# Graph network layers: masked attention, mean aggregation, hypergraph block and similarity aggregation

A Trainium2 kernel in raw Bass, and a series of changes to it. Each change is traced through the code, then its result is given.

The kernel works through 16 groups of 512 tokens, each held as four tiles of 128 partitions. Work is cut into named steps in `SCHEDULE`, whose streams N, A, B and C stand for different groups in flight, and `run` walks every compute engine through that one list in the same order. SP loads inputs and stores results, ACT and DVE move PSUM results to SBUF with activations, reductions and normalisation, Pool takes part of the elementwise work, and PE forms the fp32 products that go through `product` from three matmuls per operand pair, on high and low parts. Eight PSUM banks are handed over by `full` semaphores and read-out counters. Other ordering between engines comes from explicit semaphores; for the work repeated per group, `count` derives their thresholds from the group number and the increments per group in `PER`.

## The inputs

The reference program's inputs, by name, type and shape:

~~~text
x: float32 [128, 64, 256]
adj: float32 [128, 64, 64]
nodemask: bool [128, 64]
L0_gnn_W_qkv: float32 [256, 1536]
L0_gnn_W_out: float32 [512, 256]
L0_gnn_b_out: float32 [256]
L1_gnn_W: float32 [256, 512]
L2_gnn_W1: float32 [512, 256]
L2_gnn_b1: float32 [512]
L2_gnn_gamma: float32 [512]
L2_gnn_beta: float32 [512]
L2_gnn_W2: float32 [256, 512]
L2_gnn_b2: float32 [256]
L3_gnn_Wqk: float32 [256, 256]
L3_gnn_bqk: float32 [256]
L3_gnn_Wl: float32 [256, 256]
L3_gnn_bl: float32 [256]
L3_gnn_Wr: float32 [256, 256]
L3_gnn_Wd: float32 [256, 1]
L3_gnn_bd: float32 [256]
~~~

## The kernel

This version passes the check below. Parts that the changes do not touch are left out, as marked.

~~~python
from contextlib import ExitStack
import concourse.bass as bass
from concourse import mybir
ALU = mybir.AluOpType
ACT = mybir.ActivationFunctionType
AX = mybir.AxisListType
F32 = mybir.dt.float32
F32R = mybir.dt.float32r
BF16 = mybir.dt.bfloat16
U8 = mybir.dt.uint8
P = 128
N = 64
D = 256
B = 128
H = 8
DH = 64
HID = 512
T = 4
GRP = B * N // (T * P)
TOK = T * P
C = D // P
HP = H // 2
HC = HID // P
NBIAS = HID + 3 * D
EPS_LN = 1e-5
MIX = 0.33
BIG = 2.0 ** 120
SCHEDULE = [
    ("B", "turn1", 0), ("B", "turn1", 1), ("A", "k", 1), ("B", "graph_a", 0), ("C", "scale3", 0), ("A", "k", 2),
    ("B", "graph_b", 0), ("B", "graph_m", 0), ("A", "mask", 0), ("A", "k", 3), ("B", "agg", 0), ("B", "agg", 1),
    ("B", "graph_c", 0), ("A", "mixmat", 0), ("A", "score", 0), ("A", "shift", 0), ("B", "graph_d", 0),
    ("A", "shift", 1), ("B", "mean", 0), ("B", "mean", 1), ("A", "v", 0), ("B", "scale1", 0), ("A", "v", 1), ("A", "v", 2),
    ("B", "spread", 0), ("B", "spread", 1), ("A", "v", 3), ("A", "soft", 0), ("B", "up", 0), ("A", "soft", 1), ("B", "up", 1),
    ("B", "up", 2), ("B", "up", 3), ("A", "score", 1),
    ("B", "turn_h", 0), ("B", "turn_h", 1), ("B", "turn_h", 2), ("B", "turn_h", 3), ("B", "gate", 0),
    ("A", "shift", 2), ("A", "shift", 3),
    ("N", "split", 0), ("A", "turnp", 0), ("A", "turnp", 1), ("B", "down", 0), ("A", "soft", 2), ("B", "down", 1),
    ("A", "soft", 3), ("A", "pv", 0), ("B", "hyper", 0), ("A", "pv", 1), ("B", "hyper", 1),
    ("N", "split_low", 0), ("B", "gated", 0), ("A", "turnp", 2), ("A", "turnp", 3), ("B", "gated", 1),
    ("A", "out0", 0), ("A", "pv", 2), ("A", "pv", 3), ("A", "scale0", 0), ("B", "turn3", 0), ("B", "turn3", 1),
    ("A", "out0", 1), ("B", "qk", 0), ("B", "qk", 1), ("A", "scale0", 1),
    ("N", "q", 0), ("B", "sim", 0), ("N", "q", 1), ("N", "q", 2), ("B", "turn_s", 0), ("N", "q", 3), ("B", "agg3", 0),
    ("B", "agg3", 1), ("N", "k", 0), ("B", "out3", 0), ("B", "out3", 1),
]
FILLS = {"graph_a": ["ht"], "graph_b": ["cnt"], "graph_c": ["sym"], "graph_m": ["meanT"], "graph_d": ["gT"],
         "score": ["s_even", "s_odd"], "turnp": ["pT"], "pv": ["oT"],
         "split": [], "split_low": [], "mask": [], "shift": [], "soft": [], "gate": [],
         "gated": [], "scale0": [], "scale1": [], "scale3": []}
BANK = {}
PER_BANK = [0] * 8
_turn = {True: 0, False: 4}
_order = []
# ... lines 53 to 62 left out
BEFORE = {}
# ... lines 64 to 66 left out
READ_OUT = {
    "mixmat": "mm_ready", "q": "q_ready", "k": "k_ready", "v": "v_ready", "pT": "pT_ready", "oT": "oT_lo",
    "out0": "sum0_ready", "turn1": "turn1_lo", "agg": "agg_lo", "mean": "sum1_ready", "ht": "ht_ready",
    "cnt": "dsafe", "sym": "g_ready", "meanT": "meanT_ready", "gT": "gT_ready", "spread": "spread_lo",
    "up": "relu_ready", "turn_h": "hT_lo", "down": "down_ready", "hyper": "sum2_ready", "turn3": "turn3_lo",
    "qk": "qk_tanh", "sim": "sim_ready", "turn_s": "sT_ready", "agg3": "agg3_lo", "out3": "sum3_ready",
}
PER = {
    "xT_in": 32, "x_in": 16, "adjA_in": 16, "adjB_in": 32, "mask_in": 16, "out_done": 32, "xT_hi": 2, "xT_lo": 2, "mask_rows": 2,
    "xb_ready": 1, "expA_ready": 1, "mm_ready": 1, "mix_sum": 1, "mix_ready": 1,
    "q_ready": 4, "k_ready": 4, "v_ready": 4,
    "max_ready": 4, "shift_ready": 4, "exp_ready": 4, "sum_ready": 4, "rsum_ready": 8, "prob_ready": 4,
    "attn_ready": 4, "pT_ready": 4, "oT_hi": 4, "oT_lo": 4,
    "sum0_ready": 2, "stats0": 4, "mv0": 4, "var0": 2, "rstd0": 2, "x1_ready": 2,
    "turn1_hi": 2, "turn1_lo": 2, "agg_hi": 2, "agg_lo": 2,
    "edge_ready": 1, "deg_ready": 1, "degmax": 1, "rdeg_ready": 1, "meanA_ready": 1, "ht_ready": 1,
    "cntmax": 1, "be_ready": 1, "bht_ready": 1, "dsign": 2, "dsafe": 1, "drec": 1, "dn_ready": 1,
    "g_ready": 1, "meanT_ready": 1, "gT_ready": 1,
    "sum1_ready": 2, "stats1": 4, "mv1": 4, "var1": 2, "rstd1": 2, "x2_ready": 2,
    "spread_hi": 2, "spread_lo": 2, "relu_ready": 4, "stats_h": 4, "mv_h": 4, "var_h": 4, "rstd_h": 4, "h_ready": 4,
    "hT_hi": 4, "hT_lo": 4, "down_ready": 2,
# ... lines 88 to 92 left out
def graph_layers(nc, x, x_t, adj, adj_row0, mask_rows, wqkv, w_out, b_out, w_mean_t, w1_t, b1, gamma_c, beta_c, w2_t, b2,
                 wqk_t, bqk_c, wl_t, bl, wr_t, wd_r, bd_r, ident_c, ones3_c, mrow_c, out):
    with ExitStack() as ctx:
        def sb(name, shape, dt=F32):
            return ctx.enter_context(nc.sbuf_tensor(name, shape, dt))
        def split(name, shape):
            return [sb(name + "_hi", shape, F32R), sb(name + "_lo", shape, F32R)]
        def part(pair, *at):
            return [p[at] for p in pair]
# ... lines 102 to 132 left out
        expA = sb("expA", [P, T, N])
        mm01 = sb("mm01", [P, T, N])
        mix = sb("mix", [P, T, N])
        qT = sb("qT", [P, HP, TOK])
        kT = sb("kT", [P, HP, TOK])
        v = sb("v", [P, T, 2, HP, DH])
        prob = sb("prob", [P, T, HP, 2, N])
        smax = sb("smax", [P, T, 2 * HP])
        ssum = sb("ssum", [P, T, 2 * HP])
        ssc = sb("ssc", [P, T, 2 * HP])
        srec = sb("srec", [P, T, 2 * HP])
        pT = sb("pT", [P, 2, HP, P])
        oT = split("oT", [P, HP, 2 * P])
        adjB = sb("adjB", [P, T, P])
        edge = sb("edge", [P, T, P], BF16)
        deg = sb("deg", [P, T])
        degm = sb("degm", [P, T])
        rdeg = sb("rdeg", [P, T])
        meanA = sb("meanA", [P, T, P])
# ... lines 152 to 186 left out
        def lent(ap, n, m):
            return ap.rearrange("p (c n) -> p c n", n=m)[:, 0:n, :]
        def flat(ap):
            return ap.rearrange("p t n -> p (t n)")
        raw_q, raw_k, raw_v = r[:, 0:2, :], r[:, 2:4, :], lent(flat(xl[1][:, :, :]), C, HID)
        raw_o, raw_m, raw_1 = xl[2][:, :, :], yw[:, :, :], lent(flat(xl[0][:, :, :]), C, HID)
        raw_2, raw_lr = lent(flat(raw_q), HC, D), lent(flat(raw_k), HC, D)
        raw_qk = lent(flat(hT0[:, :, :]), C, D)
        b1row, b2row = flat(bhT[0:1, :, :]), flat(meanA[0:1, :, :])
        trow = flat(meanT[0:1, :, :])[:, 0:D]
        rem = [flat(gmat[0:1, :, :]), flat(gT[0:1, :, :])]
        bank = [ctx.enter_context(nc.psum_tensor(f"bank{i}", [P, 512], F32)) for i in range(8)]
        SEM = {n: ctx.enter_context(nc.semaphore(n)) for n in PER}
        full = [ctx.enter_context(nc.semaphore(f"bank{i}_full")) for i in range(8)]
        weights_in = ctx.enter_context(nc.semaphore("weights_in"))
        qkv_in = [ctx.enter_context(nc.semaphore(f"{n}_weights_in")) for n in "qkv"]
        bias_in = ctx.enter_context(nc.semaphore("bias_in"))
        t_full = ctx.enter_context(nc.semaphore("t_full"))
        t_ready = ctx.enter_context(nc.semaphore("t_ready"))
        bias_ready = ctx.enter_context(nc.semaphore("bias_ready"))
        weights_ready = ctx.enter_context(nc.semaphore("weights_ready"))
        early_in = ctx.enter_context(nc.semaphore("early_in"))
        zero_ready = ctx.enter_context(nc.semaphore("zero_ready"))
        parted = ctx.enter_context(nc.semaphore("parted"))
        setup_dve = ctx.enter_context(nc.semaphore("setup_dve"))
        def count(sem, g, k, back=0):
            n = g * PER[sem] + (k - back * PER[sem])
            return (zero_ready, 4) if isinstance(n, int) and n <= 0 else (SEM[sem], n)
        def apart(eng, g):
            if not isinstance(g, int):
                eng.sem_inc(parted, 1)
        def unit(k):
            return prob[:, k - k % 2:k - k % 2 + 2, :, k % 2, :]
        def rows_of(ap):
            return ap.rearrange("p t h n -> p (t h) n")
        def bank_of(fill, i):
            return bank[BANK[(fill, i)][0]]
        def filled(fill, i, g, back=0):
            b, c = BANK[(fill, i)]
            n = g * PER_BANK[b] + (c + 1 - back * PER_BANK[b])
            return (zero_ready, 4) if isinstance(n, int) and n <= 0 else (full[b], n)
        def emptied(fill, i, g):
            b, (f, j), back = BEFORE[(fill, i)]
            if f in ("s_even", "s_odd"):
                return count("shift_ready", g, 2 * j + 1 + (f == "s_odd"), back)
            return count(READ_OUT[f], g, j + 1, back)
        def now_full(ins, fill, i):
            ins.then_inc(full[BANK[(fill, i)][0]], 1)
# ... lines 235 to 243 left out
        def run(steps, n, a, b, c):
            group = {"N": n, "A": a, "B": b, "C": c}
            for stream, name, i in SCHEDULE:
                if group[stream] is not None and name in steps:
                    steps[name](group[stream], i)
# ... lines 249 to 256 left out
        def _(sp):
            sp.dma_start(mcst[:, :], mrow_c).then_inc(early_in, 16)
            sp.dma_start(ident[:, :], ident_c).then_inc(early_in, 16)
            sp.dma_start(onesf[:, :], ones3_c).then_inc(early_in, 16)
            wqkv_v = wqkv.rearrange("(c k) (h i d) -> i c k h d", k=P, h=H, i=3)
            def load(n, a, b):
                if n is not None:
                    sp.wait_ge(*count("xT_lo", n, 2, 1))
                    for c in range(C):
                        sp.dma_start(xTin[:, c, :], xT_g[n][:, c, :]).then_inc(SEM["xT_in"], 16)
                if a is not None:
                    sp.wait_ge(*count("mask_rows", a, 2, 1))
                    apart(sp, a)
                    sp.dma_start(masks[:, :], mask_g[a]).then_inc(SEM["mask_in"], 16)
                    sp.wait_ge(*count("mix_sum", a, 1, 1))
                    sp.dma_start(adjA[:, :, :], adj_g[a]).then_inc(SEM["adjA_in"], 16)
                    sp.wait_ge(*count("sum0_ready", a, 2, 1))
                    sp.dma_start(xin[:, :, :], x_g[a]).then_inc(SEM["x_in"], 16)
                if b is not None:
                    sp.wait_ge(*count("meanA_ready", b, 1, 1))
                    sp.wait_ge(*count("sim_ready", b, 1, 1))
                    if isinstance(b, int) and b == 0:
                        sp.wait_ge(zero_ready, 1)
                    for h in range(2):
                        sp.dma_start(adjB[h * N:(h + 1) * N, :, h * N:(h + 1) * N],
                                     adj_h[b, h]).then_inc(SEM["adjB_in"], 16)
            def store(b):
                for i in range(2):
                    sp.wait_ge(*count("x4_ready", b, i + 1))
                    sp.dma_start(out_g[b][:, 2 * i:2 * i + 2, :], xl[3][:, 2 * i:2 * i + 2, :]).then_inc(SEM["out_done"], 16)
            load(0, None, None)
            def matrix(dst, src):
                sp.dma_start(dst, src.rearrange("(c k) n -> k c n", k=P)).then_inc(weights_in, 16)
            for i, w in enumerate((raw_q, raw_k, raw_v)):
                for c in range(C):
                    sp.dma_start(w[:, c, :].rearrange("p (h d) -> p h d", h=H), wqkv_v[i, c]).then_inc(qkv_in[i], 16)
            matrix(raw_o, w_out)
            matrix(raw_1, w1_t)
            sp.wait_ge(weights_ready, 1)
            matrix(raw_2, w2_t)
            matrix(raw_m, w_mean_t)
            matrix(raw_qk, wqk_t)
            sp.wait_ge(weights_ready, 2)
            matrix(raw_lr[:, 0:C, :], wl_t)
            matrix(raw_lr[:, C:2 * C, :], wr_t)
            sp.dma_start(bqk[:, :], bqk_c).then_inc(weights_in, 16)
            sp.dma_start(row0[:, :], adj_row0).then_inc(weights_in, 16)
            load(1, 0, None)
            load(2, 1, 0)
# ... lines 306 to 312 left out
            store(GRP - 1)
            sp.wait_ge(*count("out_done", GRP - 1, 32))
        @block.gpsimd
        def _(pool):
# ... lines 317 to 322 left out
            def bias_parts(src, lo, n):
                at = slice(lo, lo + n)
                first, second = rem[0][:, 0:n], rem[1][:, 0:n]
                before = split_steps[0]
                split_steps[0] += 6
                pool.tensor_copy(bias3[0:1, at], src).then_inc(bias_ready, 1)
                pool.wait_ge(bias_ready, before + 1)
                pool.tensor_tensor(first, src, bias3[0:1, at], ALU.subtract).then_inc(bias_ready, 1)
                pool.wait_ge(bias_ready, before + 2)
                pool.tensor_copy(bias3[32:33, at], first).then_inc(bias_ready, 1)
                pool.wait_ge(bias_ready, before + 3)
                pool.tensor_copy(second, bias3[32:33, at]).then_inc(bias_ready, 1)
                pool.wait_ge(bias_ready, before + 4)
                pool.tensor_tensor(second, first, second, ALU.subtract).then_inc(bias_ready, 1)
                pool.wait_ge(bias_ready, before + 5)
                pool.tensor_copy(bias3[64:65, at], second).then_inc(bias_ready, 1)
                pool.wait_ge(bias_ready, before + 6)
            def biases(g, i):
                if isinstance(g, int) and g == 0 and i == 0:
                    pool.wait_ge(bias_in, 16 * 8)
                    bias_parts(b1row, 0, HID)
                    bias_parts(b2row, HID, 2 * D)
                if isinstance(g, int) and g == 0 and i == 3:
                    pool.wait_ge(t_ready, 1)
                    bias_parts(trow, HID + 2 * D, D)
            def residual(g, i):
                if isinstance(g, int) and g == 0:
                    pool.wait_ge(bias_in, 16 * 8)
                pool.wait_ge(*count("x_in", g, 16))
                pool.tensor_tensor(xin[:, :, :], xin[:, :, :],
                                   bout[:, :].rearrange("p (a d) -> p a d", a=1).broadcast_to([P, T, D]),
                                   ALU.add).then_inc(SEM["xb_ready"], 1)
            def inv_root(g, layer, name, lo, hi, k):
                pool.wait_ge(*count(f"mv{name}", g, hi))
                n = "_h" if layer == 4 else str(layer)
                apart(pool, g)
                pool.tensor_scalar(var[layer][:, lo:hi], mv[layer][:, lo:hi, 1], EPS_LN, None,
                                   ALU.add).then_inc(SEM[f"var{n}"], 1)
                pool.wait_ge(*count(f"var{n}", g, k + 1))
                pool.tensor_tensor(rstd[layer][:, lo:hi], var[layer][:, lo:hi], negh[:, lo:hi],
                                   ALU.pow).then_inc(SEM[f"rstd{n}"], 1)
            def graph_a(g, i):
                pool.wait_ge(*count("rdeg_ready", g, 1))
                pool.wait_ge(*count("adjB_in", g, 32))
                pool.wait_ge(*filled("meanT", 0, g, 1))
                pool.tensor_tensor(meanA[:, :, :], adjB[:, :, :],
                                   rdeg[:, :].rearrange("p (t a) -> p t a", a=1).broadcast_to([P, T, P]),
                                   ALU.mult).then_inc(SEM["meanA_ready"], 1)
            def graph_b(g, i):
                pool.wait_ge(*count("be_ready", g, 1))
                pool.wait_ge(*count("ht_ready", g, 1))
                pool.tensor_tensor(bhT[:, :, :], hT0[:, :, :],
                                   be[:, :].rearrange("p (t a) -> p t a", a=1).broadcast_to([P, T, P]),
                                   ALU.mult).then_inc(SEM["bht_ready"], 1)
            def gate_argument(g, i):
                pool.wait_ge(*filled("turn_h", HC - 1, g))
                pool.tensor_tensor(gate[:, :, :], wd[:, :].rearrange("p (a d) -> p a d", a=1).broadcast_to([P, T, D]),
                                   deg[:, :].rearrange("p (t a) -> p t a", a=1).broadcast_to([P, T, D]),
                                   ALU.mult).then_inc(SEM["z_ready"], 1)
                pool.wait_ge(*count("z_ready", g, 1))
                pool.tensor_tensor(gate[:, :, :], gate[:, :, :],
                                   bd[:, :].rearrange("p (a d) -> p a d", a=1).broadcast_to([P, T, D]),
                                   ALU.add).then_inc(SEM["z_ready"], 1)
            def split_low(g, i):
                for c in range(C):
                    pool.wait_ge(*count("xT_hi", g, c + 1))
                    pool.tensor_tensor(xT[1][:, c, :], xTin[:, c, :], xT[0][:, c, :].bitcast(F32),
                                       ALU.subtract).then_inc(SEM["xT_lo"], 1)
            steps = {
                "mask": residual, "pv": biases, "graph_a": graph_a, "graph_b": graph_b, "gate": gate_argument, "split_low": split_low,
                "out0": lambda g, i: inv_root(g, 0, "0", 2 * i, 2 * i + 2, i),
                "mean": lambda g, i: inv_root(g, 1, "1", 2 * i, 2 * i + 2, i),
                "hyper": lambda g, i: inv_root(g, 2, "2", 2 * i, 2 * i + 2, i),
                "out3": lambda g, i: inv_root(g, 3, "3", 2 * i, 2 * i + 2, i),
                "up": lambda g, i: inv_root(g, 4, "_h", i, i + 1, i),
            }
            rounds(pool, lambda n, a, b, c: run(steps, n, a, b, c))
        @block.scalar
        def _(act):
            def row(ap, n=P):
                return ap.rearrange("(a n) -> a n", a=1).broadcast_to([n, ap.shape[0]])
            act.dma_start(gam[:, :], gamma_c).then_inc(bias_in, 16)
            act.dma_start(bet[:, :], beta_c).then_inc(bias_in, 16)
            act.dma_start(b1row, row(b1, 1)).then_inc(bias_in, 16)
            act.dma_start(b2row[:, 0:D], row(b2, 1)).then_inc(bias_in, 16)
            act.dma_start(b2row[:, D:2 * D], row(bl, 1)).then_inc(bias_in, 16)
            act.dma_start(bout[:, :], row(b_out)).then_inc(bias_in, 16)
            act.dma_start(wd[:, :], row(wd_r)).then_inc(bias_in, 16)
            act.dma_start(bd[:, :], row(bd_r)).then_inc(bias_in, 16)
            def split(g, i):
                for c in range(C):
                    act.wait_ge(*count("xT_in", g, 32))
                    act.wait_ge(*filled("v", T - 1, g, 1))
                    act.activation(xT[0][:, c, :], xTin[:, c, :], ACT.Copy).then_inc(SEM["xT_hi"], 1)
            def copy_out(g, fill, i, dst, ready, func=ACT.Copy, **kw):
                act.wait_ge(*filled(fill, i, g))
                src = bank_of(fill, i)
                act.activation(dst, src[:, :], func, **kw).then_inc(SEM[ready], 1)
            def mixmat(g, i):
                act.wait_ge(*count("adjA_in", g, 16))
                act.activation(expA[:, :, :], adjA[:, :, :], ACT.Exp, scale=-1.0).then_inc(SEM["expA_ready"], 1)
            def val(g, i):
                act.wait_ge(*filled("v", i, g))
                src = bank_of("v", i)[:, :].rearrange("n (p e d) -> n e p d", e=2, d=DH)
                for gr in range(2):
                    for e in range(2):
                        ins = act.activation(v[e * N:(e + 1) * N, i, gr, :, :], src[gr * N:(gr + 1) * N, e], ACT.Copy)
                ins.then_inc(SEM["v_ready"], 1)
            def shift(g, k):
                act.wait_ge(*count("shift_ready", g, k + 1))
                act.activation(rows_of(unit(k)), rows_of(unit(k)), ACT.Exp,
                               scale=float(DH) ** -0.5).then_inc(SEM["exp_ready"], 1)
            def pv(g, i):
                act.wait_ge(*filled("oT", i, g))
                src = bank_of("oT", i)
                ins = act.activation(oT[0][:, :, (i % 2) * P:(i % 2 + 1) * P],
                                     src[:, :].rearrange("p (a n) -> p a n", a=HP), ACT.Copy)
                ins.then_inc(SEM["oT_hi"], 1)
            def graph_a(g, i):
                act.wait_ge(*filled("ht", 0, g))
                src = bank_of("ht", 0)
                ins = act.activation(flat(hT0[:, :, :]), src[:, 0:T * P // 2].bitcast(BF16), ACT.Copy)
                ins.then_inc(SEM["ht_ready"], 1)
            def up(g, i):
                copy_out(g, "up", i, r[:, i, :], "relu_ready", ACT.Relu)
            def down(g, i):
                copy_out(g, "down", i, flat(yw[:, 2 * i:2 * i + 2, :]), "down_ready")
            def hyper(g, i):
                act.wait_ge(*count("z_ready", g, 2))
                act.activation(gate[:, 2 * i:2 * i + 2, :], gate[:, 2 * i:2 * i + 2, :], ACT.Tanh,
                               scale=0.5).then_inc(SEM["gate_ready"], 1)
            def qk(g, i):
                copy_out(g, "qk", i, qkT[:, i, :], "qk_tanh", ACT.Tanh, scale=0.25, bias=bqk[:, i:i + 1])
            steps = {
# ... lines 457 to 473 left out
        def _(dve):
            done = [0]
            def setup(ins):
                done[0] += 1
                ins.then_inc(setup_dve, 1)
                dve.wait_ge(setup_dve, done[0])
            dve.wait_ge(early_in, 16 * 3)
            dve.tensor_copy(identb[:, :], ident[:, :]).then_inc(setup_dve, 1)
            dve.tensor_copy(ones3[:, :], onesf[:, :]).then_inc(setup_dve, 1)
            done[0] = 2
            def split_weight(pair, src):
                setup(dve.tensor_copy(pair[0][:, :, :], src))
                dve.tensor_tensor(pair[1][:, :, :], src, pair[0][:, :, :].bitcast(F32),
                                  ALU.subtract).then_inc(weights_ready, 1)
            for k, (pair, src) in enumerate(((wq, raw_q), (wk, raw_k), (wv, raw_v))):
                dve.wait_ge(qkv_in[k], 16 * C)
                split_weight(pair, src)
            def wide(ap, n):
                return ap.rearrange("p (t a) -> p t a", a=1).broadcast_to([ap.shape[0], ap.shape[1], n])
            def low_part(g, fill, i, lo, hi, name):
                dve.wait_ge(*count(f"{name}_hi", g, i + 1))
                src = bank_of(fill, i)[:, :]
                if len(lo.shape) == 3:
                    src = src.rearrange("p (a n) -> p a n", a=lo.shape[1])
                dve.tensor_tensor(lo, src, hi.bitcast(F32), ALU.subtract).then_inc(SEM[f"{name}_lo"], 1)
            def low_chunk(pair, fill, name):
                return lambda g, i: low_part(g, fill, i, pair[1][:, i, :], pair[0][:, i, :], name)
            def other_weights(i):
                if i == 0:
                    dve.wait_ge(weights_in, 16 * 9)
                    split_weight(wo, raw_o)
                    split_weight(w1, raw_1)
                if i == 1:
                    split_weight(wm, raw_m)
                    split_weight(wqk, raw_qk)
                if i == 2:
                    setup(dve.tensor_scalar(raw_lr, raw_lr, 0.5, None, ALU.mult))
                    setup(dve.tensor_scalar(bqk[:, :], bqk[:, :], 0.5, None, ALU.mult))
                    split_weight(wlr, raw_lr)
                if i == 3:
                    dve.wait_ge(bias_in, 16 * 8)
                    dve.wait_ge(t_full, 1)
                    dve.tensor_copy(trow, bank[7][0:1, 0:D]).then_inc(t_ready, 1)
                    for c in range(HC):
                        ins = dve.tensor_scalar(raw_2[:, c, :], raw_2[:, c, :], gam[:, c:c + 1], None, ALU.mult)
                    setup(ins)
                    split_weight(w2, raw_2)
            def pv(g, i):
                if isinstance(g, int) and g == 0:
                    other_weights(i)
                at = slice((i % 2) * P, (i % 2 + 1) * P)
                low_part(g, "oT", i, oT[1][:, :, at], oT[0][:, :, at], "oT")
# ... lines 526 to 533 left out
            def scale(g, layer, x, lo, hi, ready, k):
                n = "_h" if layer == 4 else str(layer)
                dve.wait_ge(*count(f"rstd{n}", g, k + 1))
                for t in range(lo, hi):
                    ins = dve.tensor_scalar(x[:, t, :], x[:, t, :], mv[layer][:, t, 0:1],
                                            rstd[layer][:, t:t + 1], ALU.subtract, ALU.mult)
                ins.then_inc(SEM[ready], 1)
            def mask(g, i):
                dve.wait_ge(*count("mask_in", g, 16))
                dve.scalar_tensor_tensor(out=mi[:, :, :], in0=masks[:, 0:T * P].rearrange("p (t n) -> p t n", n=P),
# ... lines 544 to 548 left out
            def mixmat(g, i):
                dve.wait_ge(*filled("mixmat", 0, g))
                src = bank_of("mixmat", 0)
                ins = dve.tensor_scalar(flat(mm01[:, :, :]), src[:, 0:T * N], 1.0 / BIG, 1.0, ALU.mult, ALU.add)
                ins.then_inc(SEM["mm_ready"], 1)
                dve.wait_ge(*count("expA_ready", g, 1))
                dve.wait_ge(*count("adjA_in", g, 16))
                dve.tensor_tensor(mix[:, :, :], expA[:, :, :], adjA[:, :, :], ALU.add).then_inc(SEM["mix_sum"], 1)
                dve.wait_ge(*count("mm_ready", g, 1))
                dve.wait_ge(*count("mix_sum", g, 1))
                dve.scalar_tensor_tensor(out=mix[:, :, :], in0=mix[:, :, :], scalar=MIX, in1=mm01[:, :, :],
                                         op0=ALU.mult, op1=ALU.mult).then_inc(SEM["mix_ready"], 1)
            def shift(g, k):
                fill = "s_odd" if k % 2 else "s_even"
                dve.wait_ge(*filled(fill, k // 2, g))
                src = bank_of(fill, k // 2)[:, :].rearrange("p (h n) -> p h n", n=N)
                dve.tensor_reduce(smax[:, k, :], src, AX.X, ALU.max).then_inc(SEM["max_ready"], 1)
                dve.wait_ge(*count("max_ready", g, k + 1))
                dve.tensor_tensor(rows_of(unit(k)), src, wide(smax[:, k, :], N),
                                  ALU.subtract).then_inc(SEM["shift_ready"], 1)
            def soft(g, k):
                u = unit(k)
                dve.wait_ge(*count("exp_ready", g, k + 1))
                dve.tensor_reduce(ssum[:, k, :], rows_of(u), AX.X, ALU.add).then_inc(SEM["sum_ready"], 1)
                dve.wait_ge(*count("sum_ready", g, k + 1))
                dve.tensor_scalar(ssc[:, k, :], ssum[:, k, :], 1.0 / MIX, None, ALU.mult).then_inc(SEM["rsum_ready"], 1)
                dve.wait_ge(*count("rsum_ready", g, 2 * k + 1))
                dve.reciprocal(srec[:, k, :], ssc[:, k, :]).then_inc(SEM["rsum_ready"], 1)
                dve.wait_ge(*count("rsum_ready", g, 2 * k + 2))
                dve.tensor_tensor(rows_of(u), rows_of(u), wide(srec[:, k, :], N), ALU.mult)\
                   .then_inc(SEM["prob_ready"], 1)
                dve.wait_ge(*count("prob_ready", g, k + 1))
                dve.wait_ge(*count("mix_ready", g, 1))
                t = k - k % 2
                dve.tensor_tensor(u, u, mix[:, t:t + 2, :].rearrange("p t (a n) -> p t a n", a=1)
                                  .broadcast_to([P, 2, HP, N]), ALU.add).then_inc(SEM["attn_ready"], 1)
            def out0(g, i):
                lo, hi = 2 * i, 2 * i + 2
                dve.wait_ge(*filled("out0", i, g))
                src = bank_of("out0", i)
                dve.wait_ge(*count("xb_ready", g, 1))
                ins = dve.tensor_tensor(flat(xl[0][:, lo:hi, :]), src[:, :], flat(xin[:, lo:hi, :]), ALU.add)
                ins.then_inc(SEM["sum0_ready"], 1)
                dve.wait_ge(*count("sum0_ready", g, i + 1))
                norm(g, 0, xl[0], lo, hi)
            def graph_a(g, i):
                dve.wait_ge(*count("adjB_in", g, 32))
                dve.tensor_scalar(edge[:, :, :], adjB[:, :, :], 0.0, None, ALU.not_equal).then_inc(SEM["edge_ready"], 1)
                dve.tensor_reduce(deg[:, :], adjB[:, :, :], AX.X, ALU.add).then_inc(SEM["deg_ready"], 1)
                dve.wait_ge(*count("deg_ready", g, 1))
                dve.tensor_scalar(degm[:, :], deg[:, :], 1e-6, None, ALU.max).then_inc(SEM["degmax"], 1)
                dve.wait_ge(*count("degmax", g, 1))
                dve.reciprocal(rdeg[:, :], degm[:, :]).then_inc(SEM["rdeg_ready"], 1)
            def graph_b(g, i):
                dve.wait_ge(*filled("cnt", 0, g))
                src = bank_of("cnt", 0)
# ... lines 605 to 607 left out
                dve.wait_ge(*count("cntmax", g, 1))
                dve.reciprocal(be[:, :], cntm[:, :]).then_inc(SEM["be_ready"], 1)
                dve.wait_ge(*count("dsign", g, 2))
                ins = dve.scalar_tensor_tensor(out=dsafe[:, :], in0=src[:, 2 * T:3 * T], scalar=0.0, in1=dneg[:, :],
                                               op0=ALU.max, op1=ALU.add)
                ins.then_inc(SEM["dsafe"], 1)
                dve.wait_ge(*count("dsafe", g, 1))
                dve.reciprocal(drec[:, :], dsafe[:, :]).then_inc(SEM["drec"], 1)
                dve.wait_ge(*count("drec", g, 1))
                dve.tensor_tensor(dn[:, :], drec[:, :], dpos[:, :], ALU.mult).then_inc(SEM["dn_ready"], 1)
            def graph_c(g, i):
                dve.wait_ge(*filled("sym", 0, g))
                src = bank_of("sym", 0)
                dve.wait_ge(*count("dn_ready", g, 1))
                ins = dve.tensor_tensor(gmat[:, :, :], src[:, :].rearrange("p (t n) -> p t n", t=T),
                                        wide(dn[:, :], P), ALU.mult)
                ins.then_inc(SEM["g_ready"], 1)
# ... lines 625 to 635 left out
            def up(g, i):
                dve.wait_ge(*count("relu_ready", g, i + 1))
                norm(g, 4, r, i, i + 1)
                if i > 0:
                    scale(g, 4, r, i - 1, i, "h_ready", i - 1)
                if i == T - 1:
                    scale(g, 4, r, i, i + 1, "h_ready", i)
            def qk(g, i):
                dve.wait_ge(*count("qk_tanh", g, i + 1))
                dve.tensor_scalar(qkT[:, i, :], qkT[:, i, :], 1.0, None, ALU.add).then_inc(SEM["qk_ready"], 1)
# ... lines 646 to 699 left out
        def _(pe):
            pe.wait_ge(setup_dve, 2)
            def product(out_ap, pairs, bias=None):
                if bias is not None:
                    pe.matmul(out_ap, ones3[0:96, :], bias3[:, bias[0]:bias[1]], start=True, stop=False)
                for j, (l, rr) in enumerate(pairs):
                    pe.matmul(out_ap, l[0], rr[0], start=(bias is None and j == 0), stop=False)
                    pe.matmul(out_ap, l[0], rr[1], start=False, stop=False)
                    ins = pe.matmul(out_ap, l[1], rr[0], start=False, stop=(j == len(pairs) - 1))
                return ins
            def tile_of(pair, c, t):
                return [x[:, c, t * P:(t + 1) * P] for x in pair]
            def chunk(pair, c, cols=slice(None)):
                return [x[:, c, cols] for x in pair]
            def mixmat(g, i):
# ... lines 715 to 721 left out
                now_full(ins, "mixmat", 0)
            def beta_row():
                pe.wait_ge(weights_in, 16 * 9)
                pe.wait_ge(bias_in, 16 * 8)
                for c in range(HC):
                    ins = pe.matmul(bank[7][0:1, 0:D], bet[:, c:c + 1], raw_2[:, c, :], start=(c == 0),
                                    stop=(c == HC - 1))
                ins.then_inc(t_full, 1)
            def proj(name, w, g, i):
                if isinstance(g, int) and g == 0 and i == 0:
                    pe.wait_ge(weights_ready, 1 if name == "q" else 2)
                pe.wait_ge(*count("xT_lo", g, 2))
                pe.wait_ge(*emptied(name, i, g))
                dst = bank_of(name, i)
                now_full(product(dst[:, :], [(chunk(w, c, slice(i * P, (i + 1) * P)), chunk(xT, c)) for c in range(C)]), name, i)
            def val(g, i):
                if isinstance(g, int) and g == 0 and i == 0:
                    pe.wait_ge(weights_ready, 3)
                pe.wait_ge(*emptied("v", i, g))
                dst = bank_of("v", i)
                now_full(product(dst[:, :], [(tile_of(xT, c, i), chunk(wv, c)) for c in range(C)]), "v", i)
            def score(g, i):
                pe.wait_ge(*count("q_ready", g, HP))
                pe.wait_ge(*count("k_ready", g, HP))
                pe.wait_ge(*emptied("s_odd", i, g))
                dst = [bank_of("s_even", i), bank_of("s_odd", i)]
                apart(pe, g)
                for e in range(2):
                    for k in range(2):
                        pe.matmul(dst[e][:, k * HP * N:(k + 1) * HP * N], mi[:, 2 * i + k, :],
                                  mj[:, 2 * i + k:2 * i + k + 1, :].broadcast_to([4, HP, N]),
                                  start=(k == 0), stop=False, skip_group_check=True)
                ins = None
                for k in range(2):
                    for p in range(HP):
                        for gr in range(2):
                            for e in range(2):
                                tok = slice((2 * i + k) * P + gr * N, (2 * i + k) * P + (gr + 1) * N)
                                col = (k * HP + p) * N
                                ins0, ins = ins, pe.matmul(dst[e][gr * N:(gr + 1) * N, col:col + N],
                                                qT[e * DH:(e + 1) * DH, p, tok], kT[e * DH:(e + 1) * DH, p, tok],
                                                start=False, stop=(k == 1 and p == HP - 1), skip_group_check=True)
                now_full(ins0, "s_even", i)
                now_full(ins, "s_odd", i)
            def turnp(g, i):
                pe.wait_ge(*count("attn_ready", g, i - i % 2 + 2))
                pe.wait_ge(*emptied("pT", i, g))
                dst = bank_of("pT", i)
# ... lines 770 to 772 left out
                now_full(ins, "pT", i)
            def pv(g, i):
                pe.wait_ge(*count("pT_ready", g, i + 1))
                pe.wait_ge(*count("v_ready", g, i + 1))
# ... lines 777 to 784 left out
                                            pT[rows, i % 2, p, gr * N:(gr + 1) * N], start=True, stop=True,
                                            skip_group_check=True)
                now_full(ins, "oT", i)
            def two_tiles(name, i, pairs_of, bias=None):
                dst = bank_of(name, i)
                for k in range(2):
                    ins = product(dst[:, k * D:(k + 1) * D], pairs_of(2 * i + k), bias)
                now_full(ins, name, i)
            def out0(g, i):
                if isinstance(g, int) and g == 0 and i == 0:
                    beta_row()
                    pe.wait_ge(weights_ready, 4)
                pe.wait_ge(*count("oT_lo", g, 2 * i + 2))
                pe.wait_ge(*emptied("out0", i, g))
                two_tiles("out0", i, lambda t: [(tile_of(oT, p, t % 2), chunk(wo, p)) for p in range(HP)])
            def turned(name, g, i, src, ready, n):
                pe.wait_ge(*count(ready, g, n))
                pe.wait_ge(*emptied(name, i, g))
                dst = bank_of(name, i)
                for t in range(T):
                    ins = pe.transpose(dst[:, t * P:(t + 1) * P], src[:, t, i * P:(i + 1) * P], ident[:, :])
                now_full(ins, name, i)
            def graph_a(g, i):
                pe.wait_ge(*count("edge_ready", g, 1))
                pe.wait_ge(*emptied("ht", 0, g))
                dst = bank_of("ht", 0)[:, 0:T * P // 2].bitcast(BF16)
                for t in range(T):
                    ins = pe.transpose(dst[:, t * P:(t + 1) * P], edge[:, t, :], identb[:, :])
                now_full(ins, "ht", 0)
            def graph_b(g, i):
                pe.wait_ge(*count("ht_ready", g, 1))
                pe.wait_ge(*emptied("cnt", 0, g))
# ... lines 817 to 823 left out
            def graph_c(g, i):
                pe.wait_ge(*count("bht_ready", g, 1))
                pe.wait_ge(*emptied("sym", 0, g))
                dst = bank_of("sym", 0)
                for t in range(T):
                    ins = pe.matmul(dst[:, t * P:(t + 1) * P], hT0[:, t, :], bhT[:, t, :], start=True, stop=True)
                now_full(ins, "sym", 0)
            def graph_m(g, i):
                pe.wait_ge(*count("meanA_ready", g, 1))
                pe.wait_ge(*emptied("meanT", 0, g))
                dst = bank_of("meanT", 0)
                for t in range(T):
                    ins = pe.transpose(dst[:, t * P:(t + 1) * P], meanA[:, t, :], ident[:, :])
                now_full(ins, "meanT", 0)
# ... lines 838 to 851 left out
            def agg(g, i):
                pe.wait_ge(*count("meanT_ready", g, 1))
                gathered("agg", g, i, xl[0], meanT)
# ... lines 855 to 862 left out
            def spread(g, i):
                pe.wait_ge(*count("x2_ready", g, 2))
                pe.wait_ge(*count("gT_ready", g, 1))
                gathered("spread", g, i, xl[1], gT)
            def up(g, i):
                pe.wait_ge(*count("spread_lo", g, 2))
                pe.wait_ge(*emptied("up", i, g))
                dst = bank_of("up", i)
                now_full(product(dst[:, :], [(tile_of(spT, c, i), chunk(w1, c)) for c in range(C)], (0, HID)), "up", i)
            def down(g, i):
                pe.wait_ge(*count("hT_lo", g, HC))
                pe.wait_ge(*emptied("down", i, g))
                two_tiles("down", i, lambda t: [(tile_of(hT, c, t), chunk(w2, c)) for c in range(HC)],
                          (HID + 2 * D, NBIAS))
# ... lines 877 to 885 left out
            def qk(g, i):
                pe.wait_ge(*count("turn3_lo", g, 2))
                pe.wait_ge(*emptied("qk", i, g))
                dst = bank_of("qk", i)
                now_full(product(dst[:, :], [(chunk(wqk, c, slice(i * P, (i + 1) * P)), chunk(xgT, c)) for c in range(C)]), "qk", i)
# ... lines 891 to 906 left out
            def agg3_(g, i):
                pe.wait_ge(*count("sT_ready", g, 1))
                gathered("agg3", g, i, xg, sT)
            def out3(g, i):
                pe.wait_ge(*count("agg3_lo", g, 2))
                pe.wait_ge(*emptied("out3", i, g))
                two_tiles("out3", i, lambda t: [(tile_of(agg3, c, t), chunk(wlr, c)) for c in range(C)]
                          + [(tile_of(xgT, c, t), chunk(wlr, C + c)) for c in range(C)], (HID + D, HID + 2 * D))
# ... lines 915 to 926 left out
def kernel(**inputs):
# ... lines 928 to 955 left out
    for name, arr in arrays.items():
        arr = _np.ascontiguousarray(arr)
        maps[f"in_{name}"] = arr
        args.append(nc.dram_tensor(f"in_{name}", arr.shape, _mybir.dt.from_np(arr.dtype), kind="ExternalInput").ap())
    out = nc.dram_tensor("out_x", (B, N, D), F32, kind="ExternalOutput").ap()
# ... lines 961 to 964 left out
~~~

## The check

Each version is built for the chip and then run in the instruction-level simulator with its race detector on. The run must end, and the outputs must be finite and agree with the reference within bounds. A version can fail by a data race (a PSUM bank conflict among them), a semaphore race, a deadlock, NaN or inf, wrong values, a read of memory that it has not written, or a refusal by the build. The simulator fills memory that was never written with NaN and refuses most reads of bytes that still belong to an earlier tile.

## Change 1, to the kernel above

~~~diff
--- before.py
+++ after.py
@@ -735,12 +735,13 @@
                 dst = bank_of(name, i)
                 now_full(product(dst[:, :], [(chunk(w, c, slice(i * P, (i + 1) * P)), chunk(xT, c)) for c in range(C)]), name, i)
             def val(g, i):
-                if isinstance(g, int) and g == 0 and i == 0:
-                    pe.wait_ge(weights_ready, 3)
                 pe.wait_ge(*emptied("v", i, g))
                 dst = bank_of("v", i)
                 now_full(product(dst[:, :], [(tile_of(xT, c, i), chunk(wv, c)) for c in range(C)]), "v", i)
             def score(g, i):
+                if isinstance(g, int) and g == 0 and i == 0:
+                    pe.wait_ge(weights_ready, 9)
+                    pe.wait_ge(bias_ready, 18)
                 pe.wait_ge(*count("q_ready", g, HP))
                 pe.wait_ge(*count("k_ready", g, HP))
                 pe.wait_ge(*emptied("s_odd", i, g))
@@ -791,9 +792,6 @@
                     ins = product(dst[:, k * D:(k + 1) * D], pairs_of(2 * i + k), bias)
                 now_full(ins, name, i)
             def out0(g, i):
-                if isinstance(g, int) and g == 0 and i == 0:
-                    beta_row()
-                    pe.wait_ge(weights_ready, 4)
                 pe.wait_ge(*count("oT_lo", g, 2 * i + 2))
                 pe.wait_ge(*emptied("out0", i, g))
                 two_tiles("out0", i, lambda t: [(tile_of(oT, p, t % 2), chunk(wo, p)) for p in range(HP)])
~~~

The change drops PE's first-group waits from `val` and `out0`, drops the call of `beta_row` in `out0`, and makes the first `score` wait for `weights_ready` 9 and `bias_ready` 18. Two things are to be checked: whether `weights_ready` and `bias_ready` can reach those counts before the first `score` has run, and whether `t_full`, awaited in `other_weights`, is still incremented.

`weights_ready` rises by one per `split_weight`. Three calls stand in the loop over `wq`, `wk` and `wv`; the other six (`wo`, `w1`, `wm`, `wqk`, `wlr`, `w2`) stand in `other_weights`, which DVE enters from `pv`. `bias_ready` rises by six per `bias_parts`, and its third call waits for `t_ready`, which `other_weights(3)` raises. In `SCHEDULE`, `("A", "shift", 0)` stands before `("A", "pv", 0)`, and DVE's `shift` begins with `dve.wait_ge(*filled(fill, k // 2, g))` for `s_even`, a fill that PE's `score` makes.

So PE stands before `score` 0 with `weights_ready` at 3 of 9. DVE stands in `shift` 0 for the fill of that same `score`. The six missing increments lie behind DVE's wait, and the circle is closed.

The call of `beta_row` in `out0` is deleted, and with it `ins.then_inc(t_full, 1)`, so `dve.wait_ge(t_full, 1)` would block too. That wait sits in `other_weights(3)`, behind `shift` 0, so the circle is met first. The kernel deadlocks.

Verdict: it deadlocks.

Result: the version deadlocked.

~~~text
DeadlockException: Deadlock detected!
simulate(): machine quiescent with 35 timeline(s) still parked — deadlock:
  core 0 I-1211: parked on SemWait { wait: SyncWait { sync_type: semaphore, id: 197, ant_name: Some("bank0_full"), wait_mode: sem_ge_imm, wait_value: Some(3), wait_reg: None }, receive_overhead_ns: 7 }
  core 0 I-1213: parked on DeviceAcquire { device: Engine { engine: DVE, component: WAIT_STAGE }, role: OTHER, parts: DeviceParts { mask: 65535, mode: 0 } }
  core 0 I-1215: parked on DeviceAcquire { device: Engine { engine: DVE, component: WAIT_STAGE }, role: OTHER, parts: DeviceParts { mask: 65535, mode: 0 } }
  core 0 I-1217: parked on DeviceAcquire { device: Engine { engine: DVE, component: WAIT_STAGE }, role: OTHER, parts: DeviceParts { mask: 65535, mode: 0 } }
[cut]
~~~

## Change 2, to the kernel above

~~~diff
--- before.py
+++ after.py
@@ -199,7 +199,7 @@
         SEM = {n: ctx.enter_context(nc.semaphore(n)) for n in PER}
         full = [ctx.enter_context(nc.semaphore(f"bank{i}_full")) for i in range(8)]
         weights_in = ctx.enter_context(nc.semaphore("weights_in"))
-        qkv_in = [ctx.enter_context(nc.semaphore(f"{n}_weights_in")) for n in "qkv"]
+        qkv_in = ctx.enter_context(nc.semaphore("qkv_in"))
         bias_in = ctx.enter_context(nc.semaphore("bias_in"))
         t_full = ctx.enter_context(nc.semaphore("t_full"))
         t_ready = ctx.enter_context(nc.semaphore("t_ready"))
@@ -289,7 +289,7 @@
                 sp.dma_start(dst, src.rearrange("(c k) n -> k c n", k=P)).then_inc(weights_in, 16)
             for i, w in enumerate((raw_q, raw_k, raw_v)):
                 for c in range(C):
-                    sp.dma_start(w[:, c, :].rearrange("p (h d) -> p h d", h=H), wqkv_v[i, c]).then_inc(qkv_in[i], 16)
+                    sp.dma_start(w[:, c, :].rearrange("p (h d) -> p h d", h=H), wqkv_v[i, c]).then_inc(qkv_in, 16)
             matrix(raw_o, w_out)
             matrix(raw_1, w1_t)
             sp.wait_ge(weights_ready, 1)
@@ -346,8 +346,6 @@
                     pool.wait_ge(t_ready, 1)
                     bias_parts(trow, HID + 2 * D, D)
             def residual(g, i):
-                if isinstance(g, int) and g == 0:
-                    pool.wait_ge(bias_in, 16 * 8)
                 pool.wait_ge(*count("x_in", g, 16))
                 pool.tensor_tensor(xin[:, :, :], xin[:, :, :],
                                    bout[:, :].rearrange("p (a d) -> p a d", a=1).broadcast_to([P, T, D]),
@@ -486,7 +484,7 @@
                 dve.tensor_tensor(pair[1][:, :, :], src, pair[0][:, :, :].bitcast(F32),
                                   ALU.subtract).then_inc(weights_ready, 1)
             for k, (pair, src) in enumerate(((wq, raw_q), (wk, raw_k), (wv, raw_v))):
-                dve.wait_ge(qkv_in[k], 16 * C)
+                dve.wait_ge(qkv_in, 16 * C * (k + 1))
                 split_weight(pair, src)
             def wide(ap, n):
                 return ap.rearrange("p (t a) -> p t a", a=1).broadcast_to([ap.shape[0], ap.shape[1], n])
~~~

The change counts all `wqkv` loads on one semaphore, `qkv_in`, with rising thresholds, and removes the first-group wait on `bias_in` from `residual`. Two things are to be checked: whether `qkv_in` at `16 * C * (k + 1)` proves that the k-th raw weight has landed whole, and whether `bout` is certain to have landed when `residual` reads it.

`C` is 2, so the six `wqkv` loads add 16 each to `qkv_in`, 96 in all, and DVE waits for 32, 64 and 96. SP issues the six with no wait between them. The Trainium skill, on the page "DMA: Bandwidth & Descriptors", says that up to 16 engines finish a transfer independently, one increment each, and that a later transfer's completions can fill an earlier one's count. Fifteen engines through three loads give 45, and the loads of `raw_v` alone are worth 32. So `qkv_in` can pass 32 while part of `raw_q` is outstanding, and `split_weight` reads it. Only 96 is the whole sum.

`bout` arrives on ACT's queue and counts on `bias_in`. `residual` now waits for `x_in`, a transfer on SP's queue, and Pool's wait in `biases` comes at `("A", "pv", 0)`, after `("A", "mask", 0)`. This read is unordered too. It is met second: SP loads `x_in` behind `sp.wait_ge(weights_ready, 2)`, which needs DVE past its first `qkv_in` wait.

Verdict: it fails with a semaphore race.

Result: the version failed with a semaphore race.

~~~text
SemaphoreRace: DVE (I-1187) waits for semaphore $206 qkv_in >= 32, which can be met by SP (I-58) (incremented it to 16), SP (I-59) (incremented it to 32) and also by SP (I-62) (incremented it to 80), SP (I-63) (incremented it to 96): on hardware the wait may pass after either.
~~~

## Change 3, to the kernel above

~~~diff
--- before.py
+++ after.py
@@ -199,7 +199,7 @@
         SEM = {n: ctx.enter_context(nc.semaphore(n)) for n in PER}
         full = [ctx.enter_context(nc.semaphore(f"bank{i}_full")) for i in range(8)]
         weights_in = ctx.enter_context(nc.semaphore("weights_in"))
-        qkv_in = [ctx.enter_context(nc.semaphore(f"{n}_weights_in")) for n in "qkv"]
+        qkv_in = ctx.enter_context(nc.semaphore("qkv_in"))
         bias_in = ctx.enter_context(nc.semaphore("bias_in"))
         t_full = ctx.enter_context(nc.semaphore("t_full"))
         t_ready = ctx.enter_context(nc.semaphore("t_ready"))
@@ -289,7 +289,7 @@
                 sp.dma_start(dst, src.rearrange("(c k) n -> k c n", k=P)).then_inc(weights_in, 16)
             for i, w in enumerate((raw_q, raw_k, raw_v)):
                 for c in range(C):
-                    sp.dma_start(w[:, c, :].rearrange("p (h d) -> p h d", h=H), wqkv_v[i, c]).then_inc(qkv_in[i], 16)
+                    sp.dma_start(w[:, c, :].rearrange("p (h d) -> p h d", h=H), wqkv_v[i, c]).then_inc(qkv_in, 16)
             matrix(raw_o, w_out)
             matrix(raw_1, w1_t)
             sp.wait_ge(weights_ready, 1)
@@ -486,7 +486,7 @@
                 dve.tensor_tensor(pair[1][:, :, :], src, pair[0][:, :, :].bitcast(F32),
                                   ALU.subtract).then_inc(weights_ready, 1)
             for k, (pair, src) in enumerate(((wq, raw_q), (wk, raw_k), (wv, raw_v))):
-                dve.wait_ge(qkv_in[k], 16 * C)
+                dve.wait_ge(qkv_in, 16 * C * (k + 1))
                 split_weight(pair, src)
             def wide(ap, n):
                 return ap.rearrange("p (t a) -> p t a", a=1).broadcast_to([ap.shape[0], ap.shape[1], n])
~~~

The change replaces the three semaphores of the `wqkv` loads by one, `qkv_in`, on which DVE waits for `16 * C * (k + 1)` before each `split_weight`. Two things are to be checked: whether each threshold proves that every byte of the matching raw weight has landed, and whether the load of `raw_2` into `raw_q`'s bytes starts only after `split_weight` has read a complete `raw_q`.

Each of the six loads adds 16 to `qkv_in`, two loads per weight, and SP issues them back to back. DVE's first wait is for 32. Source and destination both have 128 rows outermost, which spreads a load over 16 engines. The Trainium skill, on the page "DMA: Bandwidth & Descriptors", says that these engines finish independently with one increment each, so a shared count does not tell whose bytes have landed. If fifteen engines have finished three loads, the count is 45 while the sixteenth has delivered nothing of `raw_q`. The wait for 32 therefore proves nothing about `raw_q`; 64 fails alike, and only 96 equals the total.

`raw_2` is `lent(flat(raw_q), HC, D)`, the same 1024 floats per partition. SP loads it behind `sp.wait_ge(weights_ready, 1)`, raised by the subtract in `split_weight` after `setup` has waited for the copy. Both reads thus precede the new load. The `raw_q` they read can still be incomplete, because that order rests on the wait for 32. The first wait is a semaphore race.

Verdict: it fails with a semaphore race.

Result: the version failed with a semaphore race.

~~~text
SemaphoreRace: DVE (I-1188) waits for semaphore $206 qkv_in >= 32, which can be met by SP (I-58) (incremented it to 16), SP (I-59) (incremented it to 32) and also by SP (I-62) (incremented it to 80), SP (I-63) (incremented it to 96): on hardware the wait may pass after either.
~~~

## Change 4, to the kernel above

~~~diff
--- before.py
+++ after.py
@@ -346,8 +346,6 @@
                     pool.wait_ge(t_ready, 1)
                     bias_parts(trow, HID + 2 * D, D)
             def residual(g, i):
-                if isinstance(g, int) and g == 0:
-                    pool.wait_ge(bias_in, 16 * 8)
                 pool.wait_ge(*count("x_in", g, 16))
                 pool.tensor_tensor(xin[:, :, :], xin[:, :, :],
                                    bout[:, :].rearrange("p (a d) -> p a d", a=1).broadcast_to([P, T, D]),
~~~

The change removes from `residual` the wait for `bias_in` that Pool made in the first group. Two things are to be checked: whether another wait orders the first read of `bout` in `residual` after the transfer that fills it, and whether `gate_argument` still reads `wd` and `bd` only after Pool has waited for their transfers.

`bout` is filled by `act.dma_start(bout[:, :], row(b_out)).then_inc(bias_in, 16)`, sixth of eight transfers on ACT's queue. Pool reads it in `residual`, whose remaining wait is `pool.wait_ge(*count("x_in", g, 16))`. That counts the load of `xin`, which SP issues on its own queue. The Trainium skill, on the page "DMA: Bandwidth & Descriptors", says that a transfer has landed only once its own semaphore has the full count, and that separate transfers are not ordered. Pool's wait for `bias_in` in `biases` comes at `("A", "pv", 0)`, while `residual` runs at `("A", "mask", 0)`, earlier in `SCHEDULE`. In group 0 the add can read `bout` with its transfer still in flight.

`wd` and `bd` are the last two of the eight transfers. `biases` waits for `16 * 8`, the whole sum, in group 0 of stream A. SP's `load(1, 0, None)` and `load(2, 1, 0)` place stream B one group behind, so Pool's first `gate_argument` follows that wait. The second place holds; the read of `bout` is a data race.

Verdict: it fails with a data race.

Result: the version failed with a data race.

~~~text
RaceCondition: Single-core race (core 0)
READ(bout) without proper synchronization with prior op WRITE(bout) that updates bias_in to 96, but this READ only waited on bias_in >= 0. The prior op is SDMA packets on HWDGE queue of Activation (qActDynamicHW) engines 0,1,2,3,4,5,6,7,8,9,10,11,12,13,14,15 (#5 on engine 0).
Prior Instruction I-583 : ACT DMACopy out=[dt.float32@bout_set:[[256, 128], [1, 256]]] in=[dt.float32@in_b_out_set:[[0, 128], [1, 256]]] queue=qActDynamicHW mode=Copy oob_is_err=True cce_op=AluOpType.bypass single_packet=False ant_dge_precooked=True  update:S[bias_in]+=16
Current Instruction I-212 :  PL TensorTensor wait:S[x_in]>=16 out=[dt.float32@xin_set:[[1024, 128], [1, 1024]]] in=[dt.float32@xin_set:[[1024, 128], [1, 1024]], dt.float32@bout_set:[[256, 128], [0, 4], [1, 256]]] op=AluOpType.add  update:S[xb_ready]++1
~~~

## Change 5, to the kernel above

~~~diff
--- before.py
+++ after.py
@@ -75,7 +75,7 @@
     "xT_in": 32, "x_in": 16, "adjA_in": 16, "adjB_in": 32, "mask_in": 16, "out_done": 32, "xT_hi": 2, "xT_lo": 2, "mask_rows": 2,
     "xb_ready": 1, "expA_ready": 1, "mm_ready": 1, "mix_sum": 1, "mix_ready": 1,
     "q_ready": 4, "k_ready": 4, "v_ready": 4,
-    "max_ready": 4, "shift_ready": 4, "exp_ready": 4, "sum_ready": 4, "rsum_ready": 8, "prob_ready": 4,
+    "max_ready": 4, "shift_ready": 4, "exp_ready": 4, "sum_ready": 4, "rsum_ready": 4, "prob_ready": 4,
     "attn_ready": 4, "pT_ready": 4, "oT_hi": 4, "oT_lo": 4,
     "sum0_ready": 2, "stats0": 4, "mv0": 4, "var0": 2, "rstd0": 2, "x1_ready": 2,
     "turn1_hi": 2, "turn1_lo": 2, "agg_hi": 2, "agg_lo": 2,
@@ -139,7 +139,6 @@
         prob = sb("prob", [P, T, HP, 2, N])
         smax = sb("smax", [P, T, 2 * HP])
         ssum = sb("ssum", [P, T, 2 * HP])
-        ssc = sb("ssc", [P, T, 2 * HP])
         srec = sb("srec", [P, T, 2 * HP])
         pT = sb("pT", [P, 2, HP, P])
         oT = split("oT", [P, HP, 2 * P])
@@ -388,8 +387,18 @@
                     pool.wait_ge(*count("xT_hi", g, c + 1))
                     pool.tensor_tensor(xT[1][:, c, :], xTin[:, c, :], xT[0][:, c, :].bitcast(F32),
                                        ALU.subtract).then_inc(SEM["xT_lo"], 1)
+            def soft(g, k):
+                u = unit(k)
+                pool.wait_ge(*count("rsum_ready", g, k + 1))
+                pool.tensor_tensor(rows_of(u), rows_of(u), srec[:, k, :].rearrange("p (h a) -> p h a", a=1)
+                                   .broadcast_to([P, 2 * HP, N]), ALU.mult).then_inc(SEM["prob_ready"], 1)
+                pool.wait_ge(*count("prob_ready", g, k + 1))
+                pool.wait_ge(*count("mix_ready", g, 1))
+                t = k - k % 2
+                pool.tensor_tensor(u, u, mix[:, t:t + 2, :].rearrange("p t (a n) -> p t a n", a=1)
+                                   .broadcast_to([P, 2, HP, N]), ALU.add).then_inc(SEM["attn_ready"], 1)
             steps = {
-                "mask": residual, "pv": biases, "graph_a": graph_a, "graph_b": graph_b, "gate": gate_argument, "split_low": split_low,
+                "soft": soft, "mask": residual, "pv": biases, "graph_a": graph_a, "graph_b": graph_b, "gate": gate_argument, "split_low": split_low,
                 "out0": lambda g, i: inv_root(g, 0, "0", 2 * i, 2 * i + 2, i),
                 "mean": lambda g, i: inv_root(g, 1, "1", 2 * i, 2 * i + 2, i),
                 "hyper": lambda g, i: inv_root(g, 2, "2", 2 * i, 2 * i + 2, i),
@@ -501,6 +510,7 @@
             def other_weights(i):
                 if i == 0:
                     dve.wait_ge(weights_in, 16 * 9)
+                    setup(dve.tensor_scalar(raw_o, raw_o, MIX, None, ALU.mult))
                     split_weight(wo, raw_o)
                     split_weight(w1, raw_1)
                 if i == 1:
@@ -556,8 +566,7 @@
                 dve.tensor_tensor(mix[:, :, :], expA[:, :, :], adjA[:, :, :], ALU.add).then_inc(SEM["mix_sum"], 1)
                 dve.wait_ge(*count("mm_ready", g, 1))
                 dve.wait_ge(*count("mix_sum", g, 1))
-                dve.scalar_tensor_tensor(out=mix[:, :, :], in0=mix[:, :, :], scalar=MIX, in1=mm01[:, :, :],
-                                         op0=ALU.mult, op1=ALU.mult).then_inc(SEM["mix_ready"], 1)
+                dve.tensor_tensor(mix[:, :, :], mix[:, :, :], mm01[:, :, :], ALU.mult).then_inc(SEM["mix_ready"], 1)
             def shift(g, k):
                 fill = "s_odd" if k % 2 else "s_even"
                 dve.wait_ge(*filled(fill, k // 2, g))
@@ -567,21 +576,10 @@
                 dve.tensor_tensor(rows_of(unit(k)), src, wide(smax[:, k, :], N),
                                   ALU.subtract).then_inc(SEM["shift_ready"], 1)
             def soft(g, k):
-                u = unit(k)
                 dve.wait_ge(*count("exp_ready", g, k + 1))
-                dve.tensor_reduce(ssum[:, k, :], rows_of(u), AX.X, ALU.add).then_inc(SEM["sum_ready"], 1)
+                dve.tensor_reduce(ssum[:, k, :], rows_of(unit(k)), AX.X, ALU.add).then_inc(SEM["sum_ready"], 1)
                 dve.wait_ge(*count("sum_ready", g, k + 1))
-                dve.tensor_scalar(ssc[:, k, :], ssum[:, k, :], 1.0 / MIX, None, ALU.mult).then_inc(SEM["rsum_ready"], 1)
-                dve.wait_ge(*count("rsum_ready", g, 2 * k + 1))
-                dve.reciprocal(srec[:, k, :], ssc[:, k, :]).then_inc(SEM["rsum_ready"], 1)
-                dve.wait_ge(*count("rsum_ready", g, 2 * k + 2))
-                dve.tensor_tensor(rows_of(u), rows_of(u), wide(srec[:, k, :], N), ALU.mult)\
-                   .then_inc(SEM["prob_ready"], 1)
-                dve.wait_ge(*count("prob_ready", g, k + 1))
-                dve.wait_ge(*count("mix_ready", g, 1))
-                t = k - k % 2
-                dve.tensor_tensor(u, u, mix[:, t:t + 2, :].rearrange("p t (a n) -> p t a n", a=1)
-                                  .broadcast_to([P, 2, HP, N]), ALU.add).then_inc(SEM["attn_ready"], 1)
+                dve.reciprocal(srec[:, k, :], ssum[:, k, :]).then_inc(SEM["rsum_ready"], 1)
             def out0(g, i):
                 lo, hi = 2 * i, 2 * i + 2
                 dve.wait_ge(*filled("out0", i, g))
~~~

The change moves the last two steps of `soft` from DVE to Pool, drops `ssc`, and applies `MIX` to `raw_o` instead of to the softmax and `mix`. Two things are to be checked: whether `prob`, `srec` and `mix` are rewritten for the next group only after Pool has finished with them, and whether scaling `raw_o` once reproduces the factor on both terms.

Pool raises `attn_ready` once per `k`, after both of its operations on that unit, so 4 means that it has finished with `prob`, `srec` and `mix` for the group. PE's `turnp` 2 and 3 wait for 4, and PE reaches `pv` 3 after them. That fill lets ACT raise `oT_hi` to 4, for which DVE waits in `low_part` of `pv` 3. The next group's first writers, DVE's `mixmat`, `shift` and the `reciprocal` in `soft`, are DVE steps of a later round, behind that wait; ACT's exponential on `prob` waits for DVE's `shift_ready`, and Pool's own writes wait for `rsum_ready`. Within a group, `rsum_ready` rises once per `k`, matching its new 4, and Pool's multiply follows DVE's reduction through it. The add waits for `prob_ready` and `mix_ready`.

Before, `prob` held `MIX` times the softmax plus `MIX` times the mixing matrix. Both terms pass linearly through `v` and then `wo`. Now `raw_o` is multiplied by `MIX` once, in group 0 at `i == 0`, and `setup` waits for it before `split_weight(wo, raw_o)`. `bout` enters through `residual`, outside that product, and stays unscaled. The output is unchanged except for rounding.

Verdict: it passes the check.

Result: the version passed the check.

## Change 6, on top of change 5

~~~diff
--- before.py
+++ after.py
@@ -29,18 +29,17 @@
     ("B", "turn1", 0), ("B", "turn1", 1), ("A", "k", 1), ("B", "graph_a", 0), ("C", "scale3", 0), ("A", "k", 2),
     ("B", "graph_b", 0), ("B", "graph_m", 0), ("A", "mask", 0), ("A", "k", 3), ("B", "agg", 0), ("B", "agg", 1),
     ("B", "graph_c", 0), ("A", "mixmat", 0), ("A", "score", 0), ("A", "shift", 0), ("B", "graph_d", 0),
-    ("A", "shift", 1), ("B", "mean", 0), ("B", "mean", 1), ("A", "v", 0), ("B", "scale1", 0), ("A", "v", 1), ("A", "v", 2),
-    ("B", "spread", 0), ("B", "spread", 1), ("A", "v", 3), ("A", "soft", 0), ("B", "up", 0), ("A", "soft", 1), ("B", "up", 1),
-    ("B", "up", 2), ("B", "up", 3), ("A", "score", 1),
+    ("A", "shift", 1), ("B", "mean", 0), ("B", "mean", 1), ("A", "v", 0), ("B", "scale1", 0), ("A", "v", 1),
+    ("A", "v", 2), ("A", "soft", 0), ("A", "soft", 1), ("B", "spread", 0), ("B", "spread", 1), ("A", "v", 3),
+    ("B", "up", 0), ("B", "up", 1), ("B", "up", 2), ("B", "up", 3), ("A", "score", 1),
     ("B", "turn_h", 0), ("B", "turn_h", 1), ("B", "turn_h", 2), ("B", "turn_h", 3), ("B", "gate", 0),
-    ("A", "shift", 2), ("A", "shift", 3),
-    ("N", "split", 0), ("A", "turnp", 0), ("A", "turnp", 1), ("B", "down", 0), ("A", "soft", 2), ("B", "down", 1),
-    ("A", "soft", 3), ("A", "pv", 0), ("B", "hyper", 0), ("A", "pv", 1), ("B", "hyper", 1),
-    ("N", "split_low", 0), ("B", "gated", 0), ("A", "turnp", 2), ("A", "turnp", 3), ("B", "gated", 1),
-    ("A", "out0", 0), ("A", "pv", 2), ("A", "pv", 3), ("A", "scale0", 0), ("B", "turn3", 0), ("B", "turn3", 1),
-    ("A", "out0", 1), ("B", "qk", 0), ("B", "qk", 1), ("A", "scale0", 1),
-    ("N", "q", 0), ("B", "sim", 0), ("N", "q", 1), ("N", "q", 2), ("B", "turn_s", 0), ("N", "q", 3), ("B", "agg3", 0),
-    ("B", "agg3", 1), ("N", "k", 0), ("B", "out3", 0), ("B", "out3", 1),
+    ("A", "shift", 2), ("A", "shift", 3), ("N", "split", 0), ("A", "turnp", 0), ("A", "turnp", 1),
+    ("B", "down", 0), ("A", "soft", 2), ("B", "down", 1), ("A", "soft", 3), ("A", "pv", 0), ("B", "hyper", 0),
+    ("A", "pv", 1), ("B", "hyper", 1), ("N", "split_low", 0), ("B", "gated", 0), ("A", "turnp", 2), ("A", "turnp", 3),
+    ("B", "gated", 1), ("A", "out0", 0), ("A", "pv", 2), ("A", "pv", 3), ("A", "scale0", 0),
+    ("B", "turn3", 0), ("B", "turn3", 1), ("N", "q", 0), ("B", "qk", 0), ("B", "qk", 1), ("A", "out0", 1),
+    ("B", "sim", 0), ("A", "scale0", 1), ("N", "q", 1), ("N", "q", 2), ("B", "turn_s", 0), ("N", "q", 3),
+    ("B", "agg3", 0), ("B", "agg3", 1), ("N", "k", 0), ("B", "out3", 0), ("B", "out3", 1),
 ]
 FILLS = {"graph_a": ["ht"], "graph_b": ["cnt"], "graph_c": ["sym"], "graph_m": ["meanT"], "graph_d": ["gT"],
          "score": ["s_even", "s_odd"], "turnp": ["pT"], "pv": ["oT"],
@@ -387,18 +386,8 @@
                     pool.wait_ge(*count("xT_hi", g, c + 1))
                     pool.tensor_tensor(xT[1][:, c, :], xTin[:, c, :], xT[0][:, c, :].bitcast(F32),
                                        ALU.subtract).then_inc(SEM["xT_lo"], 1)
-            def soft(g, k):
-                u = unit(k)
-                pool.wait_ge(*count("rsum_ready", g, k + 1))
-                pool.tensor_tensor(rows_of(u), rows_of(u), srec[:, k, :].rearrange("p (h a) -> p h a", a=1)
-                                   .broadcast_to([P, 2 * HP, N]), ALU.mult).then_inc(SEM["prob_ready"], 1)
-                pool.wait_ge(*count("prob_ready", g, k + 1))
-                pool.wait_ge(*count("mix_ready", g, 1))
-                t = k - k % 2
-                pool.tensor_tensor(u, u, mix[:, t:t + 2, :].rearrange("p t (a n) -> p t a n", a=1)
-                                   .broadcast_to([P, 2, HP, N]), ALU.add).then_inc(SEM["attn_ready"], 1)
             steps = {
-                "soft": soft, "mask": residual, "pv": biases, "graph_a": graph_a, "graph_b": graph_b, "gate": gate_argument, "split_low": split_low,
+                "mask": residual, "pv": biases, "graph_a": graph_a, "graph_b": graph_b, "gate": gate_argument, "split_low": split_low,
                 "out0": lambda g, i: inv_root(g, 0, "0", 2 * i, 2 * i + 2, i),
                 "mean": lambda g, i: inv_root(g, 1, "1", 2 * i, 2 * i + 2, i),
                 "hyper": lambda g, i: inv_root(g, 2, "2", 2 * i, 2 * i + 2, i),
~~~

The change reorders `SCHEDULE`, with `soft` 0 and 1 earlier and `q` 0 before `qk`, and removes Pool's `soft` with its entry in `steps`. Two things are to be checked: whether every wait, bank hand-overs included, is met by work that its engine reaches in the new order, and whether `prob` is still normalised and `attn_ready` still incremented before `turnp`.

Every compute engine walks `SCHEDULE` through `run`. Ahead of `("A", "turnp", 0)` the new order moves only `soft` 0 and 1, past `spread`, `v` 3 and `up` 0. `FILLS` gives `soft` an empty list, so the order of bank fills up to `turnp` 0 is unchanged, and `shift` 0 and 1, which `soft` needs, still stand before it. The entries that move among fills, such as `q` 0 and `out0` 1, lie behind `turnp` 0. The order blocks nothing up to there.

In the version it starts from, DVE's `soft` ends with `dve.reciprocal(srec[:, k, :], ssum[:, k, :])`, which raises `rsum_ready`. The multiply by `srec`, the add of `mix` and the increment of `attn_ready` stood in Pool's `soft`, now deleted. `prob` is left unnormalised, and `attn_ready` stays at 0.

PE's `turnp` 0 waits for `attn_ready` 2 and never passes. PE never reaches `pv` 0, so ACT gets no `oT` fill, `oT_hi` stays at 0, and DVE stops in `low_part`. Pool's `inv_root` for `out0` then waits for `mv0`, which depends on `out0`'s result. Everything stands still.

Verdict: it deadlocks.

Result: the version deadlocked.

~~~text
DeadlockException: Deadlock detected!
simulate(): machine quiescent with 31 timeline(s) still parked — deadlock:
  core 0 I-1252: parked on SemWait { wait: SyncWait { sync_type: semaphore, id: 125, ant_name: Some("oT_hi"), wait_mode: sem_ge_imm, wait_value: Some(1), wait_reg: None }, receive_overhead_ns: 7 }
  core 0 I-1253: parked on DeviceAcquire { device: Engine { engine: DVE, component: WAIT_STAGE }, role: OTHER, parts: DeviceParts { mask: 65535, mode: 0 } }
  core 0 I-1255: parked on DeviceAcquire { device: Engine { engine: DVE, component: WAIT_STAGE }, role: OTHER, parts: DeviceParts { mask: 65535, mode: 0 } }
  core 0 I-1256: parked on DeviceAcquire { device: Engine { engine: DVE, component: WAIT_STAGE }, role: OTHER, parts: DeviceParts { mask: 65535, mode: 0 } }
[cut]
~~~
